# A change to a kernel

A Trainium2 kernel in raw Bass. Each change is traced through the code before it is run; then its result is given, and at the end why.

## The inputs

From the reference program:

~~~python
kernel_name = 'mk_adaln_ffn_d4_seqx_r8_2e5187'
~~~

The reference program's inputs, by name, type and shape:

~~~text
x: float32 [64, 32, 512]
cond_128: float32 [64, 128]
fside_S_0: float32 [32]
L0_cond_weight: float32 [32, 8, 9]
L0_cond_c_weight: float32 [32, 128]
L0_ffn_base_W: float32 [512, 512]
L0_ffn_gate_W: float32 [28, 512]
L0_ffn_lora_A: float32 [28, 8, 512]
L0_ffn_lora_B: float32 [28, 512, 8]
L1_cond_W0: float32 [128, 128]
L1_cond_b0: float32 [128]
L1_cond_W1: float32 [128, 128]
L1_cond_b1: float32 [128]
L1_cond_W2: float32 [128, 8]
L1_cond_b2: float32 [8]
L1_cond_weight: float32 [8, 32, 32, 1]
L1_cond_bias_k: float32 [8, 32]
L1_ffn_w: float32 [512, 512]
L1_ffn_b: float32 [512]
L2_cond_W0: float32 [128, 128]
L2_cond_b0: float32 [128]
L2_cond_W1: float32 [128, 128]
L2_cond_b1: float32 [128]
L2_cond_W2: float32 [128, 8]
L2_cond_b2: float32 [8]
L2_cond_weight: float32 [8, 32, 32, 1]
L2_cond_bias_k: float32 [8, 32]
L2_ffn_W_gate: float16 [1792, 512]
L2_ffn_W_up: float16 [1792, 512]
L2_ffn_W_down: float16 [512, 1792]
L3_cond_W0: float32 [128, 128]
L3_cond_b0: float32 [128]
L3_cond_W1: float32 [128, 128]
L3_cond_b1: float32 [128]
L3_cond_W2: float32 [128, 8]
L3_cond_b2: float32 [8]
L3_cond_weight: float32 [8, 32, 32, 1]
L3_cond_bias_k: float32 [8, 32]
L3_ffn_gate_w: float32 [513, 3]
L3_ffn_gate_b: float32 [3]
L3_ffn_w1: float32 [3, 512, 512]
L3_ffn_b1: float32 [3, 512]
L3_ffn_w2: float32 [3, 512, 512]
L3_ffn_b2: float32 [3, 512]
~~~

## The kernel

This version passes the check below. Parts that the changes do not touch are left out, as marked.

~~~python
from contextlib import ExitStack
import concourse.bass as bass
from concourse import mybir
F32 = mybir.dt.float32
F32R = mybir.dt.float32r
I32 = mybir.dt.int32
BF16 = mybir.dt.bfloat16
U32 = mybir.dt.uint32
ALU = mybir.AluOpType
ACT = mybir.ActivationFunctionType
AX = mybir.AxisListType
P = 128
BATCH, CH, D = 64, 32, 512
BPT = P // CH
TILES = BATCH // BPT
# ... lines 16 to 18 left out
KT = D // P
TAPS, CONV_GROUPS = 9, 4
PH = 4
# ... lines 22 to 24 left out
ER = E0 * RANK
HB = ER // 2
LORA_SCALE = 2.0
MIX = 8
MIXC = 132
HID = 128
COND_LAYERS = 3
AGW = CH * CH
AGB = AGW + CH
# ... lines 34 to 39 left out
FT = D // P
VIS = int(CH * 0.3)
LAG2, HSLOTS = 2, 3
SLOTS, SINGLE, EARLY = BATCH // BPT, 14, 10
# ... lines 44 to 50 left out
class Chain:
    def __init__(self, eng, sem):
        self.eng, self.sem, self.base, self.k = eng, sem, 0, 0
    def begin(self, base):
        self.base, self.k = base, 0
    def link(self, ins):
        self.k += 1
        ins.then_inc(self.sem, 1)
        self.eng.wait_ge(self.sem, self.base + self.k)
# ... lines 60 to 64 left out
def build(nc, x_rows, x_taps, cond_t, fside, cw_t, conv_w, l0_w, l0_ga, l0_lb,
          mlp_w01, mlp_w2, mlp_b01, mlp_b2, mix_w, l1_w, l1_b,
          wg, wu, wd, gate_w, gate_w_last, gate_b, w1, b1, w2, b2, out):
    with ExitStack() as ctx:
        def sb(name, shape, dt, stack=ctx):
            return stack.enter_context(nc.sbuf_tensor(name, shape, dt))
        def sem(name):
            return ctx.enter_context(nc.semaphore(name))
# ... lines 73 to 76 left out
        aggd = nc.dram_tensor("aggd", [COND_LAYERS * BATCH, AGB], F32, kind="Internal").ap()
# ... lines 78 to 95 left out
        ones = sb("ones", [P, P], F32)
# ... lines 97 to 101 left out
        with ExitStack() as st:
            conv_raw = sb("conv_raw", [P, SHIFTS, P], F32, st)
            ga_raw = sb("ga_raw", [P, KT, ER + E0], F32, st)
            w0_raw = sb("w0_raw", [P, KT, D], F32, st)
            lb_raw = sb("lb_raw", [HB, 2, D], F32, st)
            w1_raw = sb("w1_raw", [P, KT, D], F32, st)
            wq_rows = sb("wq_rows", [P, KT, D], BF16, st)
            condt = sb("condt", [P, BATCH], F32, st)
            cw4 = sb("cw4", [P, P], F32, st)
            fs4 = sb("fs4", [P, 1], F32, st)
            mw01 = sb("mw01", [P, COND_LAYERS, 2, HID], F32, st)
# ... lines 113 to 129 stand in the diff
        wur = sb("wur", [P, MT * D], F32R)
        with ExitStack() as st:
            wda = sb("wda", [P, W1_AT + 8 * D * 2], F32R, st)
        with ExitStack() as st:
# ... lines 134 to 137 left out
        with ExitStack() as st:
# ... lines 139 to 163 left out
            gah = sb("gah", [P, KT, ER + E0], F32R, st)
            gal = sb("gal", [P, KT, ER + E0], F32R, st)
            w0h = sb("w0h", [P, KT, D], F32R, st)
            w0l = sb("w0l", [P, KT, D], F32R, st)
            lbh = sb("lbh", [HB, 2, D], F32R, st)
# ... lines 169 to 211 left out
        rt = sb("rt", [P, 200], F32)
# ... lines 213 to 221 left out
        bank = [ctx.enter_context(nc.psum_tensor(f"bank{i}", [P, 512], F32)) for i in range(8)]
        p_cv, p_tt, p_gh, p_c1, p_qt, p_y1 = bank[0], bank[1], bank[2], bank[4], bank[5], bank[6]
        p_ga, p_ht = p_gh[:, 0:ER + E0], p_gh[0:HB, 256:512]
        p_y0 = (bank[3], bank[7])
# ... lines 226 to 232 stand in the diff
        s_m1, s_g1, s_at, s_att, s_atc, s_agc = (
            sem(f"s_{n}") for n in "m1 g1 at att atc agc".split())
        s_sw, s_wqf, s_wqr, s_wqt, s_wqc = (sem(f"s_{n}") for n in "sw wqf wqr wqt wqc".split())
        ch_set = sem("ch_set")
        d_tap, d_xin, d_st1 = ([sem(f"d_{n}{i}") for i in range(2)] for n in "tap xin st1_".split())
        (s_taph, s_tapl, s_cv, s_cvs, s_tt, s_t0h, s_t0l, s_ga, s_gd, s_ge, s_hm, s_ht, s_hth, s_htl, s_base, s_y0,
         s_x1, s_x1h, s_x1l, s_x1b, s_bdf, s_bdh, s_bdl, s_cd1, s_c1, s_qb, s_qt, s_qtc, s_y1, s_yt, s_x2) = (
            sem(f"s1_{n}") for n in ("taph tapl cv cvs tt t0h t0l ga gd ge hm ht hth htl base y0 "
                                     "x1 x1h x1l x1b bdf bdh bdl cd1 c1 qb qt qtc y1 yt x2").split())
        ch_gate, ch_q = sem("ch_gate"), sem("ch_q")
        d_xc = [sem(f"d_xc{i}") for i in range(2)]
        d_bias, d_xres, d_st = sem("d_bias"), sem("d_xres"), sem("d_st")
        s_xch, s_xclp, s_xcld, s_gf, s_gh, s_gl, s_cond, s_tf, s_th, s_tld, s_tlp, s_res, s_tr2, s_te2 = (
            sem(f"s2_{n}") for n in "xch xclp xcld gf gh gl cond tf th tld tlp res tr2 te2".split())
        d_w2, d_raw = sem("d_w2"), sem("d_raw")
        d_late = [sem(f"d_late{i}") for i in range(2)]
        s_w3, s_w4 = sem("s_w3"), sem("s_w4")
        s_gate, s_up, s_sil, s_hf, s_hh, s_hl, s_down = (sem(f"s2_{n}") for n in "gate up sil hf hh hl down".split())
        d_b1, d_b2, d_tsd, d_gsd = (sem(f"d3_{n}") for n in "b1 b2 tsd gsd".split())
        d_gb, d_out = ([sem(f"d3_{n}{i}") for i in range(2)] for n in "gb out".split())
        d_gt, d_gg = [sem(f"d3_gt{i}") for i in range(3)], [sem(f"d3_gg{i}") for i in range(4)]
        (s_k, s_x3h, s_x3l, s_c3, s_te, s_lg, s_rsum, s_dd, s_ee, s_miss, s_gates, s_cls, s_clsd, s_ranks,
         s_hot, s_perm, s_idx) = (sem(f"r_{n}") for n in ("k x3h x3l c3 te lg rsum dd ee miss gates cls clsd ranks "
                                                         "hot perm idx").split())
        (s_xt, s_xth, s_xtl, s_pre, s_s1, s_f1, s_f2, s_hw, s_tr, s_hth3, s_htl3, s_dn, s_out) = (
            sem(f"s3_{n}") for n in "xt xth xtl pre s1 f1 f2 hw tr hth htl dn out".split())
        d_end, s_prod = sem("d3_end"), sem("s3_prod")
        ch_rt, ch_b, ch_xb = sem("ch_rt"), sem("ch_b"), sem("ch_xb")
        block = ctx.enter_context(nc.Block())
        @block.sync
        def _(sp):
# ... lines 264 to 273 left out
                sp.dma_start(xd[t], xo[:, t % 2]).then_inc(d_st1[t % 2], 16)
            load_tap(0)
            sp.dma_start(condt[:], cond_t).then_inc(d_cond, 16)
# ... lines 277 to 286 stand in the diff
            sp.dma_start(b1b[:], l1_b.partition_broadcast(P)).then_inc(d_b1b, 16)
            load_tap(2)
            sp.dma_start(gwb[:], gate_w_last.partition_broadcast(P)).then_inc(d_l3, 16)
            sp.dma_start(gbb[:], gate_b.partition_broadcast(P)).then_inc(d_l3, 16)
            def store_agg(l):
                sp.wait_ge(s_agc, 3 * (l + 1))
                sp.dma_start(aggd[l * BATCH:(l + 1) * BATCH, :], aggs[:, l]).then_inc(d_agg, 16)
            def tables(l):
                sp.wait_ge(d_agg, 16 * (l + 1))
                mixed = aggd[l * BATCH:(l + 1) * BATCH, :].rearrange("(t b) n -> b t n", b=BPT)
                for b in range(BPT):
                    rows = slice(CH * b, CH * (b + 1))
                    dst = ag1[rows] if l == 0 else ag23[rows, (l - 1) * TILES:l * TILES]
                    sp.dma_start(dst, mixed[b, :, 0:AGW].rearrange("t (i o) -> i t o", i=CH)).then_inc(d_tab, 16)
                for b in range(BPT):
                    rows = slice(CH * b, CH * (b + 1))
                    sp.dma_start(bcol23[rows, (l - 1) * TILES:l * TILES] if l else bcol1[rows],
                                 mixed[b, :, AGW:AGB].rearrange("t o -> o t"),
# ... lines 305 to 316 left out
            def load_bias():
                sp.dma_start(bias23[:].rearrange("p (b o) -> p b o", o=CH),
                             aggd[BATCH:GT * BPT + BATCH, AGW:AGB].partition_broadcast(P)).then_inc(d_bias, 16)
# ... lines 320 to 389 left out
            rows = [sp.value_load(idx[CH * q:CH * q + 1, SLOTS - 1:SLOTS], min_val=0, max_val=(BATCH - 1) * CH) for q in (0, 1)]
# ... lines 391 to 393 left out
            for q, at in zip((0, 1), rows):
                sp.dma_start(out.rearrange("t p d -> (t p) d")[bass.ds(at, CH), :],
                             ob[CH * q:CH * (q + 1), (SLOTS - 1) % 2]).then_inc(d_end, 16)
            sp.wait_ge(d_end, 16 * BPT)
        @block.gpsimd
        def _(pool):
            nc.gpsimd.memset(ident[:], 0.0).then_inc(s_const, 1)
            nc.gpsimd.memset(mask4[:], 1.0).then_inc(s_const, 1)
            nc.gpsimd.memset(first[:], 0.0).then_inc(s_const, 1)
            nc.gpsimd.memset(ones[:], 1.0).then_inc(s_const, 1)
            nc.gpsimd.iota(iota[:], [[1, E0]], base=0, channel_multiplier=0,
                           allow_small_or_imprecise_dtypes=True).then_inc(s_const, 1)
            pool.wait_ge(s_const, 5)
            nc.gpsimd.affine_select(out=ident[:], in_=ident[:], compare_op=ALU.not_equal, fill=1.0, base=0,
                                    pattern=[[-1, P]], channel_multiplier=1).then_inc(s_const, 1)
            nc.gpsimd.affine_select(out=mask4[:], in_=mask4[:], compare_op=ALU.is_ge, fill=0.0, base=0,
                                    pattern=[[-CH, BPT]], channel_multiplier=1).then_inc(s_const, 1)
            nc.gpsimd.affine_select(out=first[:].rearrange("p (b c) -> p b c", c=CH),
                                    in_=first[:].rearrange("p (b c) -> p b c", c=CH), compare_op=ALU.not_equal,
                                    fill=1.0, base=0, pattern=[[-CH, BPT], [0, CH]], channel_multiplier=1).then_inc(s_const, 1)
# ... lines 414 to 420 stand in the diff
                        dst[:, n].rearrange("p (b o) -> p b o", b=BPT),
                        table[:, n:n + 1, :].to_broadcast([P, BPT, CH]),
                        mask4[:].unsqueeze(2).to_broadcast([P, BPT, CH]), ALU.mult)
                return ins
            def tap_lo(t):
                pool.wait_ge(s_taph, t + 1)
                nc.gpsimd.tensor_tensor(tapl[:], tap[:, t % 2], taph[:].bitcast(F32), ALU.subtract).then_inc(s_tapl, 1)
            def x1_lo(t):
                pool.wait_ge(s_x1h, t + 1)
                nc.gpsimd.tensor_tensor(x1l[:], x1[:], x1h[:].bitcast(F32), ALU.subtract).then_inc(s_x1l, 1)
            def diag_lo(t):
                pool.wait_ge(s_bdh, t + 1)
                nc.gpsimd.tensor_tensor(bd1l[:, t % 2], bd1f[:, t % 2], bd1h[:, t % 2].bitcast(F32),
                                        ALU.subtract).then_inc(s_bdl, 1)
# ... lines 435 to 456 left out
            def diag_rest(n):
                pool.wait_ge(s_gh, n + 1)
                nc.gpsimd.tensor_tensor(bdl[:], bdf[:], bdh[:].bitcast(F32), ALU.subtract).then_inc(s_gl, 1)
            def x_lo(c, j):
                pool.wait_ge(s_xch, c * GT + j + 1)
                nc.gpsimd.tensor_tensor(xcl[:, j % 2], xc[:, j % 2], xch[:, j % 2].bitcast(F32), ALU.subtract).then_inc(s_xclp, 1)
            def t_lo():
                for kt in (0, 2):
                    pool.wait_ge(s_th, kt + 1)
                    nc.gpsimd.tensor_tensor(tl[:, kt], tf[:, kt], th[:, kt].bitcast(F32), ALU.subtract).then_inc(s_tlp, 1)
            W2_COLS = KT * M2 // W2_CHUNKS
            def load_w2(q, matrices):
                cols = slice(q * W2_COLS, (q + 1) * W2_COLS)
                for dst, src in matrices:
                    pool.dma_start(dst[:, cols], src[:, cols]).then_inc(d_w2, 16)
            def step(t):
                x1_lo(t - 1)
                diag_lo(t - 1)
                if t + 2 < TILES:
                    tap_lo(t + 2)
# ... lines 477 to 486 left out
                if t == 2:
                    pool.wait_ge(d_agg, 16 * COND_LAYERS)
                    pool.wait_ge(s_wqt, 4)
                    pool.wait_ge(s_w0l, KT)
                    pool.wait_ge(s_gas, 2)
                    pool.wait_ge(s_lbs, 2)
                    pool.wait_ge(s_atc, 1)
# ... lines 494 to 511 stand in the diff
                nc.gpsimd.tensor_scalar(w1_raw[:, k], w1_raw[:, k], wsc[:, 2, k:k + 1], MAGIC, ALU.mult, ALU.add).then_inc(s_wqf, 1)
            x1_lo(0)
            diag_tile(0)
            diag_lo(0)
            tap_lo(3)
# ... lines 517 to 526 left out
            def split3(e):
                at = W1_AT + e * 8 * D
                for half in range(2):
                    done = 8 * e + 4 * half
                    if done:
                        pool.wait_ge(s_w3, done)
# ... lines 533 to 537 left out
                    for k in range(2):
                        hi = slice(at + (2 * half + k) * D, at + (2 * half + k + 1) * D)
                        lo = slice(hi.start + KT * D, hi.stop + KT * D)
                        pool.wait_ge(s_w3, done + k + 1)
                        nc.gpsimd.tensor_tensor(wda[:, lo], raw3[:, k], wda[:, hi].bitcast(F32), ALU.subtract).then_inc(s_w3, 1)
            LATE_W = ([("w2", n) for n in range(6)] + [x for k in range(KT) for x in (("w2", 6 + k), ("w1", k))]
                      + [("w2", 10), ("w2", 11)])
            def late_load(n):
                kind, k = LATE_W[n]
                src = w2[:, k // FT, k % FT] if kind == "w2" else w1[:, 2, k]
                pool.dma_start(raw3[:, n % 2], src).then_inc(d_late[n % 2], 16)
            def late_split(n):
# ... lines 550 to 559 left out
                nc.gpsimd.tensor_tensor(lo, raw3[:, n % 2], hi.bitcast(F32), ALU.subtract).then_inc(s_w4, 1)
# ... lines 561 to 563 left out
            def constants():
# ... lines 565 to 578 left out
                def blocks(m, op, base, step, channel):
                    view = m[:].rearrange("p (b c) -> p b c", c=CH)
                    return nc.gpsimd.affine_select(out=view, in_=view, compare_op=op, fill=0.0, base=base,
                                                   pattern=[[step, BPT], [0, CH]], channel_multiplier=channel).then_inc(s_k, 1)
                blocks(mvis, ALU.is_ge, 0, -CH, 1)
                blocks(mtxt, ALU.is_ge, -VIS, -CH, 1)
                nc.gpsimd.affine_select(out=selw[:, 60:64], in_=selw[:, 60:64], compare_op=ALU.not_equal, fill=1.0, base=0,
                                        pattern=[[-CH, BPT]], channel_multiplier=1).then_inc(s_k, 1)
                nc.gpsimd.affine_select(out=low[:], in_=low[:], compare_op=ALU.is_ge, fill=0.0, base=-1,
                                        pattern=[[1, BATCH]], channel_multiplier=-1).then_inc(s_k, 1)
# ... lines 589 to 591 left out
            def x3_lo(c, j):
                pool.wait_ge(s_x3h, c * GT + j + 1)
                nc.gpsimd.tensor_tensor(xcl[:, j % 2], xres[:, j], xch[:, j % 2].bitcast(F32), ALU.subtract).then_inc(s_x3l, 1)
# ... lines 595 to 688 left out
        def _(act):
# ... lines 690 to 694 left out
            def tap_hi(t):
                act.wait_ge(d_tap[t % 2], 16 * (t // 2 + 1))
                if t >= 1:
                    act.wait_ge(s_cv, t)
                nc.scalar.activation(taph[:], tap[:, t % 2], ACT.Copy).then_inc(s_taph, 1)
            def conv_out(t):
                act.wait_ge(s_cv, t + 1)
                if t >= 1:
                    act.wait_ge(s_tt, t)
                for b in range(BPT):
                    ins = nc.scalar.activation(cvf[:, b], p_cv[:, b * P:(b + 1) * P], ACT.Identity,
                                               bias=biasb[:, t * BPT + b:t * BPT + b + 1])
                ins.then_inc(s_cvs, 1)
            def t0_hi(t):
                act.wait_ge(s_tt, t + 1)
                if t >= 1:
                    act.wait_ge(s_base, t)
                nc.scalar.activation(t0h[:].rearrange("p a n -> p (a n)"), p_tt[:], ACT.Copy).then_inc(s_t0h, 1)
# ... lines 713 to 735 stand in the diff
            def mixed(l):
                act.wait_ge(s_att, l + 2)
                for src, c0, c1_ in ((bank[5], 0, 3), (bank[6], 3, 6), (bank[4], 6, 8)):
                    nc.scalar.activation(aggs[:, l, c0 * MIXC:c1_ * MIXC], src[0:BATCH, 0:(c1_ - c0) * MIXC], ACT.Copy).then_inc(s_agc, 1)
            def x1_hi(t):
# ... lines 741 to 743 left out
                nc.scalar.activation(x1h[:], x1[:], ACT.Copy).then_inc(s_x1h, 1)
            def diag_hi1(t):
# ... lines 746 to 748 left out
                nc.scalar.activation(bd1h[:, t % 2], bd1f[:, t % 2], ACT.Copy).then_inc(s_bdh, 1)
            def gate_exp(t):
                act.wait_ge(s_gd, t + 1)
                nc.scalar.activation(gs[:, 4:5], gs[:, 3:4], ACT.Exp).then_inc(s_ge, 1)
            def integers_t(t):
# ... lines 754 to 756 left out
                nc.scalar.activation(qt[:].rearrange("p a n -> p (a n)"), p_qt[:].bitcast(BF16)[:, 0:D],
                                     ACT.Copy).then_inc(s_qtc, 1)
            def hidden_hi(t):
# ... lines 760 to 762 left out
                nc.scalar.activation(hts[:, 0].rearrange("p b n -> p (b n)"), p_ht, ACT.Copy).then_inc(s_hth, 1)
# ... lines 764 to 770 left out
            def x_hi(c, j, k, wait_cond=True):
# ... lines 772 to 774 left out
                nc.scalar.activation(xch[:, j % 2], xc[:, j % 2], ACT.Copy).then_inc(s_xch, 1)
            def diag_hi(n):
                act.wait_ge(s_gf, n + 1)
                nc.scalar.activation(bdh[:], bdf[:], ACT.Copy).then_inc(s_gh, 1)
            def t_hi():
                for kt in range(KT):
                    act.wait_ge(s_tf, kt + 1)
                    nc.scalar.activation(th[:, kt], tf[:, kt], ACT.Copy).then_inc(s_th, 1)
            def t_hi_p(c):
                for kt in range(KT):
                    act.wait_ge(s_tr2, (c - 1) * KT + kt + 1)
                    nc.scalar.activation(th[:, kt], p_pre[kt][:], ACT.Copy).then_inc(s_th, 1)
# ... lines 787 to 797 left out
            def step(t):
                x1_hi(t - 1)
                diag_hi1(t - 1)
                gate_exp(t)
                if t + 1 < TILES:
                    conv_out(t + 1)
                if t + 2 < TILES:
                    tap_hi(t + 2)
# ... lines 806 to 812 left out
                if t + 1 < TILES:
                    t0_hi(t + 1)
                if t < TILES - 1:
# ... lines 816 to 841 stand in the diff
            conv_out(2)
            mixed(2)
            tap_hi(3)
            t0_hi(2)
# ... lines 846 to 857 left out
            def x3_hi(c, j):
# ... lines 859 to 863 left out
                nc.scalar.activation(xch[:, j % 2], xres[:, j], ACT.Copy).then_inc(s_x3h, 1)
            def x3_last_hi(k):
# ... lines 866 to 868 left out
                nc.scalar.activation(xlh[:], xres[:, GT - 1 - k], ACT.Copy).then_inc(s_x3h, 1)
# ... lines 870 to 880 left out
            def route_exp(c):
                act.wait_ge(s_dd, c + 1)
                nc.scalar.activation(rt[:, EE:EE + 8], rt[:, DD:DD + 8], ACT.Exp).then_inc(s_ee, 1)
# ... lines 884 to 889 left out
            for s in range(GROUPS):
                c = s - 1
                for m in range(MT):
# ... lines 893 to 903 left out
                    nc.scalar.activation(hh[:, m % HSLOTS], hf[:, m % 2], ACT.Copy).then_inc(s_hh, 1)
# ... lines 905 to 925 left out
            def tokens_hi(t):
# ... lines 927 to 929 left out
                nc.scalar.activation(xch[:, t % 2], bank[3][:], ACT.Copy).then_inc(s_xth, 1)
            def hidden3_hi(p):
# ... lines 932 to 934 left out
                nc.scalar.activation(hth[:, p % 2], bank[7 - p % 2][:], ACT.Copy).then_inc(s_hth3, 1)
            def functions(p):
# ... lines 937 to 942 left out
                if kind in "AB1":
                    nc.scalar.activation(f2[:, p % 2], s1[:, p % 2], ACT.Gelu).then_inc(s_f2, 1)
            def bias_products(t):
# ... lines 946 to 950 left out
                if t < SINGLE:
                    act.wait_ge(s_idx, 1 if t < EARLY else 2)
                    lacks = flags(act.value_load(meta[0:1, t:t + 1], min_val=0, max_val=2))
                    rows_ = [b2c[:, bass.ds(lacks[0] * D, D)], b2c[:, bass.ds(2 * D - lacks[1] * D, D)]]
                    gates = (GF, GS)
                else:
                    rows_, gates = [b2c[:, e * D:(e + 1) * D] for e in range(E3)], (A0, G1, G2)
                if t:
                    act.wait_ge(ch_xb, BIAS_SUMS[t])
                for dst, src, g in zip(prods, rows_, gates):
                    nc.scalar.activation(dst, src, ACT.Copy, scale=xgg[:, t % 4, g:g + 1]).then_inc(s_prod, 1)
# ... lines 962 to 985 left out
            rows = [act.value_load(idx[CH * q:CH * q + 1, SLOTS - 1:SLOTS], min_val=0, max_val=(BATCH - 1) * CH) for q in (2, 3)]
# ... lines 987 to 989 left out
            for q, at in zip((2, 3), rows):
                act.dma_start(out.rearrange("t p d -> (t p) d")[bass.ds(at, CH), :],
                              ob[CH * q:CH * (q + 1), (SLOTS - 1) % 2]).then_inc(d_end, 16)
            act.wait_ge(d_end, 16 * BPT)
        @block.vector
        def _(dve):
# ... lines 996 to 1001 stand in the diff
            v.tensor_tensor(gal[:], ga_raw[:], gah[:].bitcast(F32), ALU.subtract).then_inc(s_gas, 1)
            def t0_lo(t):
# ... lines 1004 to 1011 stand in the diff
            def softmax_one():
                dve.wait_ge(s_m1, 2 * COND_LAYERS + 2)
                dve.wait_ge(d_mlp, 64)
                logits = bank[4][0:BATCH, 0:COND_LAYERS * MIX].rearrange("p (l k) -> p l k", k=MIX)
                chain.link(v.tensor_tensor(att[:], logits, mb2[:], ALU.add))
                chain.link(v.tensor_reduce(attm[:, 0, :], att[:], AX.X, ALU.max))
                v.tensor_tensor(att[:], att[:], rows(0), ALU.subtract).then_inc(s_at, 1)
            def softmax_two():
                dve.wait_ge(s_g1, 2 * COND_LAYERS + 2)
# ... lines 1021 to 1031 stand in the diff
                dve.wait_ge(ch_gate, t * GATE_LINKS + k)
            def quant_done(t, k):
                dve.wait_ge(ch_q, t * QUANT_LINKS + k)
            def row_sum_0(t):
# ... lines 1036 to 1042 left out
            def absmax(t):
                dve.wait_ge(s_c1, t + 1)
                v.tensor_reduce(sx[:, 0:1], c1[:], AX.X, ALU.max, apply_absolute_value=True).then_inc(ch_q, 1)
# ... lines 1046 to 1051 left out
            def rounded(t):
                quant_done(t, 3)
                v.tensor_scalar(c1[:], c1[:], sx[:, 2:3], MAGIC, ALU.mult, ALU.add).then_inc(ch_q, 1)
            def integers(t):
# ... lines 1056 to 1058 left out
                v.tensor_scalar(qb[:], c1[:], MAGIC, QMAX, ALU.subtract, ALU.min).then_inc(s_qb, 1)
# ... lines 1060 to 1065 left out
            def hidden_lo(t):
                dve.wait_ge(s_hth, t + 1)
                v.tensor_tensor(hts[:, 1].rearrange("p b n -> p (b n)"), p_ht,
                                hts[:, 0].rearrange("p b n -> p (b n)").bitcast(F32), ALU.subtract).then_inc(s_htl, 1)
            def gating(t, q):
# ... lines 1071 to 1079 left out
                v.tensor_tensor(gs[:, 3:4], mx8[:, 1:2], mx8[:, 0:1], ALU.subtract).then_inc(s_gd, 1)
# ... lines 1081 to 1087 left out
            def gated(t):
# ... lines 1089 to 1102 left out
                v.tensor_tensor(hm[:].rearrange("p (e r) -> p e r", r=RANK),
                                p_ga[:, 0:ER].rearrange("p (e r) -> p e r", r=RANK),
                                g0[:, 2].unsqueeze(2).to_broadcast([P, E0, RANK]), ALU.mult).then_inc(s_hm, 1)
            def weight_scales():
                dve.wait_ge(d_w1, 16)
                chain.link(v.tensor_reduce(wsc[:, 0, :], w1_raw[:], AX.X, ALU.max, apply_absolute_value=True))
                chain.link(v.tensor_scalar(wsc[:, 1, :], wsc[:, 0, :], 1.0 / QMAX, QEPS, ALU.mult, ALU.max))
# ... lines 1110 to 1124 left out
                        v.tensor_copy(wq[:, k], bank[6 - k // 2][:].bitcast(BF16)[:, (k % 2) * D:(k % 2 + 1) * D]).then_inc(s_wqc, 1)
                if t >= 2:
                    scaled_back(t - 2)
            def weight_integers():
# ... lines 1129 to 1146 stand in the diff
            def quantised(t):
                absmax(t)
                scale(t)
                inverse(t)
                rounded(t)
                integers(t)
            def x_lo(c, tiles=(2, 3)):
                for j in tiles:
                    dve.wait_ge(s_xch, c * GT + j + 1)
                    v.tensor_tensor(xcl[:, j % 2], xc[:, j % 2], xch[:, j % 2].bitcast(F32), ALU.subtract).then_inc(s_xcld, 1)
            def t_rows():
                dve.wait_ge(s_cond, GT)
                dve.wait_ge(d_bias, 16)
                def lo(kt):
                    dve.wait_ge(s_th, kt + 1)
                    v.tensor_tensor(tl[:, kt], tf[:, kt], th[:, kt].bitcast(F32), ALU.subtract).then_inc(s_tld, 1)
# ... lines 1163 to 1167 left out
            def t_lo_p(c):
                for kt in range(KT):
                    dve.wait_ge(s_th, c * KT + kt + 1)
                    v.tensor_tensor(tl[:, kt], p_pre[kt][:], th[:, kt].bitcast(F32), ALU.subtract).then_inc(s_tld, 1)
            def residual(c, done, value):
                dve.wait_ge(done, value)
# ... lines 1174 to 1191 left out
            def logits(c, k, experts=range(E3)):
# ... lines 1193 to 1200 left out
                if E3 - 1 in experts:
                    v.tensor_reduce(rt[:, ABS + j:ABS + j + 1], tf[:, j], AX.X, ALU.add, apply_absolute_value=True).then_inc(s_lg, 1)
# ... lines 1203 to 1214 left out
            def others(c):
# ... lines 1216 to 1222 left out
                v.tensor_tensor(rt[:, DD:DD + 8].rearrange("p (q j) -> p q j", q=2),
                                rt[:, TMP + 36:TMP + 44].rearrange("p (q j) -> p q j", q=2),
                                col(TMP + 28).unsqueeze(1).to_broadcast([P, 2, GT]), ALU.subtract).then_inc(s_dd, 1)
                a0, b0, c0 = (col(LL + 12 + GT * e) for e in range(E3))
# ... lines 1227 to 1309 left out
            def indices(ph):
# ... lines 1311 to 1313 left out
                part = idf[:, 0, 0:n * BPT].rearrange("p (t q) -> p t q", q=BPT)
# ... lines 1315 to 1365 left out
            def hidden3_lo(p):
                dve.wait_ge(s_hth3, p + 1)
                v.tensor_tensor(htl[:, p % 2], bank[7 - p % 2][:], hth[:, p % 2].bitcast(F32), ALU.subtract).then_inc(s_htl3, 1)
# ... lines 1369 to 1444 left out
        def _(pe):
            mm = nc.tensor.matmul
            def conv(t):
                pe.wait_ge(s_tapl, t + 1)
                if t >= 1:
                    pe.wait_ge(s_cvs, t)
                n = 0
                for s in range(SHIFTS):
                    for w, x in parts((cvh[:, s], cvl[:, s]), (taph[:, :, s:s + P], tapl[:, :, s:s + P])):
                        last = mm(p_cv[:].rearrange("p (b n) -> p b n", b=BPT), w, x, start=(n == 0), stop=(n == 3 * SHIFTS - 1))
                        n += 1
                last.then_inc(s_cv, 1)
            def positions(t):
                pe.wait_ge(s_cvs, t + 1)
                if t >= 1:
                    pe.wait_ge(s_t0l, t)
                both = p_tt[:].rearrange("p (a b c) -> p a b c", a=PH, b=BPT)
                for b in range(BPT):
                    last = nc.tensor.transpose(both[:, :, b], cvf[:, b], ident[:])
                last.then_inc(s_tt, 1)
            def keep_busy(n):
# ... lines 1466 to 1486 stand in the diff
                    last = mm(bank[4][0:BATCH, l * MIX:(l + 1) * MIX], hid2[:, l], mw2[:, l], start=True, stop=True)
                last.then_inc(s_m1, 1)
# ... lines 1489 to 1505 stand in the diff
                for k in range(PH):
                    if ready:
                        pe.wait_ge(ready, k + 1)
                    for x, w in ((t0h, weights[0]), (t0h, weights[1]), (t0l, weights[0])):
                        last = mm(dst, x[:, k], w[:, k, :], start=(n == 0), stop=(stop and n == 3 * PH - 1),
# ... lines 1511 to 1513 left out
            def router(t):
                pe.wait_ge(s_t0l, t + 1)
                if t == 0:
                    pe.wait_ge(s_gas, 2)
                else:
                    pe.wait_ge(s_htl, t)
                features(p_ga, (gah, gal), True).then_inc(s_ga, 1)
            def base(t):
                if t >= 2:
                    pe.wait_ge(s_x1, t - 1)
                features(p_y0[t % 2][:], (w0h, w0l), False, None if t else s_w0l).then_inc(s_base, 1)
            def hidden(t):
                pe.wait_ge(s_hm, t + 1)
                if t >= 1:
                    pe.wait_ge(s_htl, t)
                for b in range(2):
                    last = nc.tensor.transpose(p_ht[:, b * P:(b + 1) * P], hm[:, b * HB:(b + 1) * HB], ident[:])
                last.then_inc(s_ht, 1)
            def lora(t):
                pe.wait_ge(s_htl, t + 1)
                if t == 0:
                    pe.wait_ge(s_lbs, 2)
                for b in range(2):
                    for n, (x, w) in enumerate(parts((hts[:, 0, b], hts[:, 1, b]), (lbh[:, b], lbl[:, b]))):
                        last = mm(p_y0[t % 2][:], x, w, start=False, stop=(b == 1 and n == 2), skip_group_check=True)
                last.then_inc(s_y0, 1)
# ... lines 1540 to 1558 left out
            def linear1(t):
# ... lines 1560 to 1562 left out
                for k in range(KT):
                    last = mm(p_y1[:], qt[:, k], wq[:, k], start=(k == 0), stop=(k == KT - 1))
                last.then_inc(s_y1, 1)
            def weights_t():
                pe.wait_ge(s_wqr, KT)
                pe.wait_ge(s_agc, 9)
                for k in range(KT):
                    for o in range(KT):
                        last = nc.tensor.transpose(bank[6 - k // 2][:].bitcast(BF16)[:, (k % 2) * D + o * P:(k % 2) * D + (o + 1) * P],
                                                   wq_rows[:, o, k * P:(k + 1) * P], identb[:])
# ... lines 1573 to 1580 stand in the diff
                    conv(t + 1)
                if t == 1:
                    mixed(2)
# ... lines 1584 to 1595 stand in the diff
                if t == 1:
                    weights_t()
# ... lines 1598 to 1604 stand in the diff
                for j in tiles:
                    if j < 2:
                        pe.wait_ge(s_xclp, j + 1)
                    else:
                        pe.wait_ge(s_xcld, j - 1)
                    for kt in (0, 1, 3, 2):
                        if j == 0 and kt == 2 and last_tile:
                            pe.wait_ge(s_htl, TILES)
                        cols = slice(kt * P, (kt + 1) * P)
                        xp = (xch[:, j % 2, cols], xcl[:, j % 2, cols])
                        for n, (x, w) in enumerate(parts(xp, (bdh[:, j], bdl[:, j]))):
                            last = mm(p_pre[kt][:, j * P:(j + 1) * P], x, w, start=(n == 0), stop=(n == 2))
# ... lines 1617 to 1683 left out
            def router_sums(c):
# ... lines 1685 to 1688 left out
                mm(ps[:, 32:44], first[:], rt[:, LL:LL + 12], start=True, stop=True).then_inc(s_rsum, 1)
# ... lines 1690 to 1850 left out
def kernel(**inputs):
# ... lines 1852 to 1866 left out
    for s in range(PH):
        for j in range(SHIFTS):
            for p in range(PH):
                if 0 <= PH * j + s - p < TAPS:
                    for g in range(CONV_GROUPS):
                        o = slice(g * gc, (g + 1) * gc)
                        conv_w[s, o, j, p, o] = w[o, :, PH * j + s - p].T
    lora_a = v["L0_ffn_lora_A"].reshape(ER, D)
    names = [f"L{l}_cond_" for l in (1, 2, 3)]
    host = {
        "x_rows": v["x"].reshape(TILES, P, D),
        "x_taps": x_taps,
        "cond_t": v["cond_128"].T,
        "fside": _np.tile(v["fside_S_0"], PH).reshape(P, 1),
        "cw_t": _np.tile(v["L0_cond_c_weight"].T, (1, PH)),
        "conv_w": conv_w.reshape(P, SHIFTS, P),
        "l0_w": v["L0_ffn_base_W"].reshape(D, P, PH).transpose(1, 2, 0),
        "l0_ga": _np.concatenate([lora_a, v["L0_ffn_gate_W"]]).reshape(ER + E0, P, PH).transpose(1, 2, 0),
        "l0_lb": v["L0_ffn_lora_B"].transpose(0, 2, 1).reshape(2, HB, D).transpose(1, 0, 2),
        "mlp_w01": _np.stack([_np.stack([v[n + "W0"], v[n + "W1"]], 1) for n in names], 1),
        "mlp_w2": _np.stack([v[n + "W2"] for n in names], 1),
        "mlp_b01": _np.stack([_np.stack([v[n + "b0"], v[n + "b1"]], 1) for n in names], 1),
        "mlp_b2": _np.stack([v[n + "b2"] for n in names]),
# ... lines 1890 to 1896 stand in the diff
        "wu": by_unit(v["L2_ffn_W_up"]),
        "wd": tiled(v["L2_ffn_W_down"].T).reshape(P, MT * D),
        "gate_w": v["L3_ffn_gate_w"][:D].T,
        "gate_w_last": v["L3_ffn_gate_w"][D],
        "gate_b": v["L3_ffn_gate_b"],
        "w1": v["L3_ffn_w1"].reshape(E3, KT, P, D).transpose(2, 0, 1, 3),
        "b1": v["L3_ffn_b1"],
# ... lines 1904 to 1909 stand in the diff
        a = _np.ascontiguousarray(host[name])
        arrays[f"in_{name}_dram"] = a
        args.append(nc.dram_tensor(f"in_{name}_dram", a.shape, _mybir.dt.from_np(a.dtype), kind="ExternalInput").ap())
# ... lines 1913 to 1915 left out
    return r.results[0]["out_0_dram"].reshape(BATCH, CH, D)
~~~

## The check

Each version is built for the chip and then run in the instruction-level simulator with its race detector on. The run must end, and the outputs must be finite and agree with the reference within bounds. A version can fail by a data race, a semaphore race, a deadlock, NaN or inf, wrong values, a read of memory that it has not written, or a refusal by the build. The simulator fills memory that was never written with NaN and refuses most reads of bytes that still belong to an earlier tile. The race detector takes semaphore waits and drains, with what follows from them, as order. Queue order serves between TensorE's matmuls and transposes, except in the row-tile case below; on another engine it does not order a compute instruction's write after an earlier compute instruction's read, whatever the distance. It also counts as data races, when nothing orders them, two engines on one PSUM bank and 32-partition quadrant, reads included; two matmuls from different row tiles of one tiling mode into one bank and quadrant; and two Pool instructions in which different Q7 cores both read or both write the same 16 partitions, the cores being counted from each operand's start partition. A wait on an engine's compute instruction covers its earlier compute instructions. Most reads of SBUF or PSUM bytes last written under another tensor's name are refused, padding included.

## Change 1, to the kernel above

~~~diff
--- before.py
+++ after.py
@@ -113,17 +113,18 @@
             mw2 = sb("mw2", [P, COND_LAYERS, MIX], F32, st)
             mb01 = sb("mb01", [P, COND_LAYERS, 2], F32, st)
             mb2 = sb("mb2", [BATCH, COND_LAYERS, MIX], F32, st)
-            mixr = sb("mixr", [BATCH, COND_LAYERS, MIXC], F32, st)
-            mixh = sb("mixh", [BATCH, COND_LAYERS, MIXC], F32R, st)
-            mixl = sb("mixl", [BATCH, COND_LAYERS, MIXC], F32R, st)
-            mix3 = sb("mix3", [3 * MIX, AGB // MIXC, COND_LAYERS, MIXC], F32R, st)
+            mixr = sb("mixr", [3 * CH, COND_LAYERS, 3 * MIXC], F32, st)
+            mixh = sb("mixh", [3 * CH, COND_LAYERS, 3 * MIXC], F32R, st)
+            mix3 = sb("mix3", [3 * CH, COND_LAYERS, 3 * MIXC], F32R, st)
+            minus = sb("minus", [3 * CH, 3 * MIX], F32, st)
+            minus1 = sb("minus1", [3 * CH, 1], F32, st)
             hid1 = sb("hid1", [P, COND_LAYERS, BATCH], F32, st)
             hid2 = sb("hid2", [P, COND_LAYERS, BATCH], F32, st)
             att = sb("att", [BATCH, COND_LAYERS, MIX], F32, st)
             atte = sb("atte", [BATCH, COND_LAYERS, MIX], F32, st)
             attm = sb("attm", [BATCH, 3, COND_LAYERS], F32, st)
-            att3 = sb("att3", [BATCH, COND_LAYERS, 3, MIX], F32R, st)
-            attt = sb("attt", [3 * MIX, COND_LAYERS, BATCH], F32R, st)
+            att3 = sb("att3", [BATCH, COND_LAYERS, 3, CH], F32R, st)
+            attt = sb("attt", [3 * CH, COND_LAYERS, BATCH], F32R, st)
             aggs = sb("aggs", [BATCH, COND_LAYERS, AGB], F32, st)
             wsc = sb("wsc", [P, 3, KT], F32, st)
         wgr = sb("wgr", [P, MT * D], F32R)
@@ -226,7 +227,7 @@
         p_acc, p_pre = bank[4:8], bank[0:4]
         d_cond, d_mlp, d_mix, d_conv, d_ga, d_w0, d_lb, d_w1, d_l3 = (
             sem(f"d_{n}") for n in "cond mlp mix conv ga w0 lb w1 l3".split())
-        s_mix, d_mst = sem("s_mix"), sem("d_mst")
+        s_mix, s_w0p = sem("s_mix"), sem("s_w0p")
         d_sw, d_swb, d_agg, d_tab, d_b1b = (sem(f"d_{n}") for n in "sw swb agg tab b1b".split())
         s_const, s_junk = sem("s_const"), sem("s_junk")
         s_cvw, s_gas, s_w0s, s_w0l, s_lbs = (sem(f"s_{n}") for n in "cvw gas w0s w0l lbs".split())
@@ -277,10 +278,11 @@
             sp.dma_start(cw4[:], cw_t).then_inc(d_cond, 16)
             sp.dma_start(fs4[:], fside).then_inc(d_cond, 16)
             sp.dma_start(ga_raw[:], l0_ga).then_inc(d_ga, 16)
-            sp.dma_start(mixr[:], mix_w).then_inc(d_mix, 16)
+            sp.dma_start(mixr[:, 0], mix_w[:, 0]).then_inc(d_mix, 16)
             sp.dma_start(w0_raw[:], l0_w).then_inc(d_w0, 16)
             load_tap(1)
             sp.dma_start(lb_raw[:], l0_lb).then_inc(d_lb, 16)
+            sp.dma_start(mixr[:, 1:], mix_w[:, 1:]).then_inc(d_mix, 16)
             load_xin(0)
             sp.dma_start(w1_raw[:], l1_w).then_inc(d_w1, 16)
             load_xin(1)
@@ -414,7 +416,11 @@
             pool.wait_ge(s_const, 8)
             nc.gpsimd.affine_select(out=mask4[:], in_=mask4[:], compare_op=ALU.is_ge, fill=0.0, base=CH - 1,
                                     pattern=[[CH, BPT]], channel_multiplier=-1).then_inc(s_const, 1)
-            pool.wait_ge(s_const, 9)
+            nc.gpsimd.memset(minus[:], 0.0).then_inc(s_const, 1)
+            pool.wait_ge(s_const, 10)
+            nc.gpsimd.affine_select(out=minus[:].rearrange("p (g k) -> p g k", k=MIX),
+                                    in_=minus[:].rearrange("p (g k) -> p g k", k=MIX), compare_op=ALU.not_equal,
+                                    fill=-1.0, base=-MIX, pattern=[[-CH, 3], [-1, MIX]], channel_multiplier=1).then_inc(s_const, 1)
             def block_diag(dst, table):
                 for n in range(dst.shape[1]):
                     ins = nc.gpsimd.tensor_tensor(
@@ -494,18 +500,20 @@
                 load_w2((t - 2) // 2, ((wgr, wg), (wur, wu)) if t % 2 else ((wda, wd),))
                 x_after_1(t - 2)
             tap_lo(0)
-            def stack_rows(r, part):
-                pool.dma_start(mix3[r * MIX:(r + 1) * MIX].rearrange("k c l n -> k c (l n)"),
-                               part.rearrange("q l n -> q (l n)")).then_inc(d_mst, 16)
+            def rounded(dst, src, done):
+                nc.gpsimd.tensor_scalar(dst, src, 1.0, 1.0, ALU.mult, ALU.mult).then_inc(done, 1)
+            pool.wait_ge(d_ga, 16)
+            rounded(gah[:], ga_raw[:], s_gas)
             pool.wait_ge(d_mix, 16)
-            nc.gpsimd.tensor_scalar(mixh[:], mixr[:], 1.0, 1.0, ALU.mult, ALU.mult).then_inc(s_mix, 1)
-            pool.wait_ge(s_mix, 1)
-            stack_rows(0, mixh[:])
-            stack_rows(2, mixh[:])
+            rounded(mixh[:, 0], mixr[:, 0], s_mix)
+            tap_lo(1)
+            pool.wait_ge(d_w0, 16)
+            rounded(w0h[:, 2], w0_raw[:, 2], s_w0p)
+            rounded(w0h[:, 3], w0_raw[:, 3], s_w0p)
             pool.wait_ge(s_mix, 2)
-            stack_rows(1, mixl[:])
-            tap_lo(1)
-            pool.wait_ge(s_lbs, 2)
+            pool.wait_ge(s_hm, 1)
+            pool.wait_ge(d_mix, 32)
+            rounded(mixh[:, 1:], mixr[:, 1:], s_mix)
             tap_lo(2)
             pool.wait_ge(s_sw, 1)
             for k in range(KT):
@@ -713,23 +721,23 @@
             tap_hi(0)
             act.wait_ge(d_conv, 16)
             nc.scalar.activation(cvh[:], conv_raw[:], ACT.Copy).then_inc(s_cvw, 1)
+            act.wait_ge(s_const, 4)
+            nc.scalar.activation(rt[:, 192:193], ones[:, 0:1], ACT.Gelu)
             act.wait_ge(s_m1, 1)
             act.wait_ge(d_cond, 48)
             nc.scalar.activation(biasb[:], bank[7][:, 0:BATCH], ACT.Identity, bias=fs4[:]).then_inc(s_g1, 1)
+            act.wait_ge(s_g1, 1)
+            conv_out(0)
             act.wait_ge(d_mlp, 64)
             act.wait_ge(s_m1, COND_LAYERS + 1)
             for l in range(COND_LAYERS):
                 nc.scalar.activation(hid1[:, l], bank[5][:, l * BATCH:(l + 1) * BATCH], ACT.Gelu,
                                      bias=mb01[:, l, 0:1]).then_inc(s_g1, 1)
-            act.wait_ge(d_ga, 16)
-            nc.scalar.activation(gah[:], ga_raw[:], ACT.Copy).then_inc(s_gas, 1)
-            act.wait_ge(s_g1, 1)
-            conv_out(0)
+            t0_hi(0)
             act.wait_ge(s_m1, 2 * COND_LAYERS + 1)
             for l in range(COND_LAYERS):
                 nc.scalar.activation(hid2[:, l], bank[6][:, l * BATCH:(l + 1) * BATCH], ACT.Gelu,
                                      bias=mb01[:, l, 1:2]).then_inc(s_g1, 1)
-            t0_hi(0)
             tap_hi(1)
             def w0_hi(k):
                 nc.scalar.activation(w0h[:, k], w0_raw[:, k], ACT.Copy).then_inc(s_w0s, 1)
@@ -816,26 +824,24 @@
                     mixed1(t - 1)
                 if t == 9:
                     diag_hi(0)
+            act.wait_ge(s_at, 1)
+            nc.scalar.activation(atte[:], att[:], ACT.Exp).then_inc(s_g1, 1)
             act.wait_ge(d_w0, 16)
             w0_hi(0)
+            gate_exp(0)
             w0_hi(1)
-            act.wait_ge(s_at, 1)
-            nc.scalar.activation(atte[:], att[:], ACT.Exp).then_inc(s_g1, 1)
-            gate_exp(0)
-            w0_hi(2)
-            w0_hi(3)
-            act.wait_ge(d_lb, 16)
-            nc.scalar.activation(lbh[:], lb_raw[:], ACT.Copy).then_inc(s_lbs, 1)
             conv_out(1)
             act.wait_ge(s_const, 9)
             nc.scalar.activation(identb[:], ident[:], ACT.Copy).then_inc(s_atc, 1)
             act.wait_ge(s_att, 1)
-            nc.scalar.activation(attt[:].rearrange("k l b -> k (l b)"), bank[5][0:3 * MIX, 0:COND_LAYERS * BATCH],
+            nc.scalar.activation(attt[:].rearrange("k l b -> k (l b)"), bank[5][0:3 * CH, 0:COND_LAYERS * BATCH],
                                  ACT.Copy).then_inc(s_atc, 1)
+            act.wait_ge(d_lb, 16)
+            nc.scalar.activation(lbh[:], lb_raw[:], ACT.Copy).then_inc(s_lbs, 1)
             t0_hi(1)
-            tap_hi(2)
             hidden_hi(0)
             mixed(0)
+            tap_hi(2)
             mixed(1)
             gate_exp(1)
             x1_hi(0)
@@ -996,6 +1002,9 @@
             v = nc.vector
             chain = Chain(dve, ch_set)
             v.memset(junk[:], 1.0).then_inc(s_junk, 1)
+            v.memset(att3[:].bitcast(F32), 0.0)
+            dve.wait_ge(s_const, 11)
+            chain.link(v.tensor_reduce(minus1[:], minus[:], AX.X, ALU.add))
             dve.wait_ge(s_cvw, 1)
             v.tensor_tensor(cvl[:], conv_raw[:], cvh[:].bitcast(F32), ALU.subtract).then_inc(s_cvw, 1)
             dve.wait_ge(s_gas, 1)
@@ -1004,8 +1013,11 @@
                 dve.wait_ge(s_t0h, t + 1)
                 v.tensor_tensor(t0l[:].rearrange("p a n -> p (a n)"), p_tt[:], t0h[:].rearrange("p a n -> p (a n)").bitcast(F32),
                                 ALU.subtract).then_inc(s_t0l, 1)
-            dve.wait_ge(s_mix, 1)
-            v.tensor_tensor(mixl[:], mixr[:], mixh[:].bitcast(F32), ALU.subtract).then_inc(s_mix, 1)
+            def mix_rows(part, done):
+                dve.wait_ge(s_mix, done)
+                v.scalar_tensor_tensor(mix3[:, part], mixh[:, part].bitcast(F32), minus1[:], mixr[:, part], ALU.mult,
+                                       ALU.add).then_inc(s_mix, 1)
+            mix_rows(slice(0, 1), 1)
             t0_lo(0)
             def rows(n):
                 return attm[:, n, :].unsqueeze(2).to_broadcast([BATCH, COND_LAYERS, MIX])
@@ -1021,11 +1033,16 @@
                 chain.link(v.tensor_reduce(attm[:, 1, :], atte[:], AX.X, ALU.add))
                 chain.link(v.reciprocal(attm[:, 2, :], attm[:, 1, :]))
                 chain.link(v.tensor_tensor(att[:], atte[:], rows(2), ALU.mult))
-                chain.link(v.tensor_copy(att3[:, :, 0], att[:]))
-                v.tensor_copy(att3[:, :, 1], att3[:, :, 0].bitcast(F32))
-                v.tensor_tensor(att3[:, :, 2], att[:], att3[:, :, 0].bitcast(F32), ALU.subtract).then_inc(s_at, 1)
+                every = att[:].unsqueeze(2).to_broadcast([BATCH, COND_LAYERS, 3, MIX])
+                chain.link(v.tensor_copy(att3[:, :, :, 0:MIX], every))
+                v.tensor_copy(att3[:, :, :, MIX:2 * MIX], every)
+                v.tensor_tensor(att3[:, :, :, 2 * MIX:3 * MIX], every, att3[:, :, :, 0:MIX].bitcast(F32),
+                                ALU.subtract).then_inc(s_at, 1)
             def w0_lo(k):
-                dve.wait_ge(s_w0s, k + 1)
+                if k < 2:
+                    dve.wait_ge(s_w0s, k + 1)
+                else:
+                    dve.wait_ge(s_w0p, k - 1)
                 v.tensor_tensor(w0l[:, k], w0_raw[:, k], w0h[:, k].bitcast(F32), ALU.subtract).then_inc(s_w0l, 1)
             GATE_LINKS, QUANT_LINKS = 9, 4
             def gate_done(t, k):
@@ -1129,18 +1146,17 @@
                 for k in range(KT):
                     dve.wait_ge(s_wqf, k + 1)
                     v.tensor_scalar(wq_rows[:, k], w1_raw[:, k], MAGIC, QMAX, ALU.subtract, ALU.min).then_inc(s_wqr, 1)
-            w0_lo(0)
-            w0_lo(1)
             softmax_one()
+            softmax_two()
             gating(0, None)
-            softmax_two()
-            w0_lo(2)
-            w0_lo(3)
+            for k in range(KT):
+                w0_lo(k)
             gated(0)
             dve.wait_ge(s_lbs, 1)
             v.tensor_tensor(lbl[:], lb_raw[:], lbh[:].bitcast(F32), ALU.subtract).then_inc(s_lbs, 1)
             hidden_lo(0)
             t0_lo(1)
+            mix_rows(slice(1, COND_LAYERS), 3)
             weight_scales()
             for t in range(1, TILES):
                 step(t)
@@ -1466,21 +1482,21 @@
                 for _ in range(n):
                     mm(bank[3][:], junk[:].bitcast(BF16)[:, 0:P], junk[:].bitcast(BF16)[:, 0:512], start=True, stop=True)
             pe.wait_ge(s_junk, 1)
-            keep_busy(15)
+            keep_busy(14)
+            pe.wait_ge(s_cvw, 2)
+            conv(0)
             pe.wait_ge(d_cond, 48)
             mm(bank[7][:, 0:BATCH], cw4[:], condt[:], start=True, stop=True).then_inc(s_m1, 1)
             pe.wait_ge(d_mlp, 64)
             for l in range(COND_LAYERS):
                 mm(bank[5][:, l * BATCH:(l + 1) * BATCH], mw01[:, l, 0], condt[:], start=True, stop=True).then_inc(s_m1, 1)
-            pe.wait_ge(s_cvw, 2)
-            conv(0)
+            keep_busy(4)
+            pe.wait_ge(s_const, 9)
+            positions(0)
             pe.wait_ge(s_g1, COND_LAYERS + 1)
             for l in range(COND_LAYERS):
                 mm(bank[6][:, l * BATCH:(l + 1) * BATCH], mw01[:, l, 1], hid1[:, l], start=True, stop=True).then_inc(s_m1, 1)
             keep_busy(4)
-            pe.wait_ge(s_const, 9)
-            positions(0)
-            keep_busy(5)
             def scores():
                 pe.wait_ge(s_g1, 2 * COND_LAYERS + 1)
                 for l in range(COND_LAYERS):
@@ -1489,17 +1505,17 @@
             def mixing_weights():
                 pe.wait_ge(s_at, 2)
                 for l in range(COND_LAYERS):
-                    last = nc.tensor.transpose(bank[5][0:3 * MIX, l * BATCH:(l + 1) * BATCH],
+                    last = nc.tensor.transpose(bank[5][0:3 * CH, l * BATCH:(l + 1) * BATCH],
                                                att3[:, l].rearrange("b r k -> b (r k)").bitcast(F32), ident[0:BATCH, 0:BATCH])
                 last.then_inc(s_att, 1)
             def mixed(l):
-                pe.wait_ge(d_mst, 48)
+                pe.wait_ge(s_mix, 2 if l == 0 else 4)
                 pe.wait_ge(s_atc, 2)
                 if l > 0:
                     pe.wait_ge(s_agc, 3 * l)
-                for dst, c0, c1_ in ((bank[5], 0, 3), (bank[6], 3, 6), (bank[4], 6, 8)):
-                    last = mm(dst[0:BATCH, 0:(c1_ - c0) * MIXC].rearrange("b (c n) -> b c n", n=MIXC), attt[:, l],
-                              mix3[:, c0:c1_, l], start=True, stop=True)
+                for g, (dst, n) in enumerate(((bank[5], 3), (bank[6], 3), (bank[4], 2))):
+                    rows_ = slice(g * CH, g * CH + 3 * MIX)
+                    last = mm(dst[0:BATCH, 0:n * MIXC], attt[rows_, l], mix3[rows_, l, 0:n * MIXC], start=True, stop=True)
                 last.then_inc(s_att, 1)
             def features(dst, weights, stop, ready=None):
                 n = 0
@@ -1573,8 +1589,6 @@
                     last.then_inc(s_wqt, 1)
             def step(t):
                 router(t)
-                if t == 0:
-                    scores()
                 if t == 1:
                     mixed(1)
                 if t + 1 < TILES:
@@ -1584,12 +1598,8 @@
                 base(t)
                 if t >= 2:
                     integers_t(t - 2)
-                if t == 0:
-                    mixing_weights()
                 if t + 1 < TILES:
                     positions(t + 1)
-                if t == 0:
-                    mixed(0)
                 hidden(t)
                 if t >= 1:
                     mix1(t - 1)
@@ -1598,7 +1608,17 @@
                 if t >= 2:
                     linear1(t - 2)
                 lora(t)
-            for t in range(TILES - 1):
+            scores()
+            keep_busy(3)
+            router(0)
+            conv(1)
+            mixing_weights()
+            base(0)
+            positions(1)
+            mixed(0)
+            hidden(0)
+            lora(0)
+            for t in range(1, TILES - 1):
                 step(t)
             def cond(tiles, last_tile=False):
                 pe.wait_ge(s_gl, 1)
@@ -1890,7 +1910,7 @@
         "mix_w": _np.concatenate([
             _np.stack([v[n + "weight"][..., 0].transpose(0, 2, 1).reshape(MIX, AGW) for n in names], 1),
             _np.stack([v[n + "bias_k"] for n in names], 1)], 2).reshape(
-                MIX, COND_LAYERS, AGB // MIXC, MIXC).swapaxes(1, 2).reshape(BATCH, COND_LAYERS, MIXC),
+                MIX, COND_LAYERS, AGB),
         "l1_w": tiled(v["L1_ffn_w"]),
         "l1_b": v["L1_ffn_b"],
         "wg": by_unit(v["L2_ffn_W_gate"]),
@@ -1904,6 +1924,13 @@
         "w2": v["L3_ffn_w2"].reshape(E3, FT, P, D).transpose(2, 0, 1, 3),
         "b2": v["L3_ffn_b2"],
     }
+    rows = host["mix_w"]
+    host["mix_w"] = _np.zeros((3, CH, COND_LAYERS, 3 * MIXC), rows.dtype)
+    for g in range(3):
+        part = rows[:, :, 3 * g * MIXC:3 * (g + 1) * MIXC]
+        for r in range(3):
+            host["mix_w"][g, r * MIX:(r + 1) * MIX, :, :part.shape[2]] = part
+    host["mix_w"] = host["mix_w"].reshape(3 * CH, COND_LAYERS, 3 * MIXC)
     nc = _bacc.Bacc("TRN2", target_bir_lowering=False, num_devices=1)
     arrays, args = {}, []
     for name in _ORDER:
~~~

### Trace

1. The hunks in order.
   - Staging: `mixr`, `mixh` and `mix3` become [96, 3, 396], `mixl` goes, `minus` and `minus1` are new, `att3` and `attt` widen to 3*32.
   - Semaphores: `d_mst` becomes `s_w0p`.
   - SP: the one `mixr` load becomes two, both on `d_mix`.
   - Pool constants: `minus`, with `s_const` running to 11.
   - Pool body: `gah`, `mixh`, `w0h[2:4]` are rounded here, and the stacking DMAs go.
   - ACT: a Gelu into `rt[:, 192:193]`, and a new order of `conv_out(0)`, `t0_hi(0)`, Exp, `lbh`, `tap_hi(2)`.
   - DVE: `att3` memset, `minus1`, `mix_rows`, new `att3` copies, new order.
   - PE: new prologue order; `mixed` uses three row groups into banks 5, 6, 4; `step(0)` is unrolled.
   - Host: `mix_w` is replicated with zero padding.

2. `minus` values. The select fills -1 where p - 8 - 32g - k = 0, so at p = 8..15, 40..47 and 72..79. Each row has at most one hit among its 24 columns, so the sum is -1 there and 0 elsewhere. `mixh*minus1 + mixr` then gives mixr - mixh in rows 8..15 of each group, and mixr rounded by the F32R write in the others. `att3` columns are hi, hi, lo. The products are hi·hi, hi·lo, lo·hi, as intended.

3. Host padding. AGB = 1056, so the groups hold 396, 396 and 264 columns; the rest and rows 24..31 are zero. Banks 5 and 6 take 396 columns and bank 4 takes 264, all under 512. The ACT copies read 3*132, 3*132 and 2*132 columns, which matches.

4. `s_const` counts. Five, then three selects make 8, `mask4` makes 9, the `minus` memset 10, the select 11. Pool's wait for 10 covers `mask4`, so `block_diag` still reads finished bytes. DVE waits for 11 before the reduce. ACT waits for 4, which is the memset of `ones`. These counts agree.

5. Unwritten bytes in `att3`? The transpose reads all 96 columns of a layer, including 24..31 of each group. `v.memset(att3...)` writes them, and the linked reduce after it makes DVE wait on a later instruction, so the memset precedes the copies. The lo subtraction reads columns 0:8 after a link. The broadcast has three free dims (3, 3, 8), which fits the three-dimensional patterns that the Trainium skill's page on DVE scalar operands and state gives for tensor_tensor.

6. Row tiles. `mixed(l)` reads rows 0..23, 32..55, 64..87, three row tiles, into banks 5, 6, 4. The same g always goes to the same bank, so no two row tiles share a bank. The transposes into bank 5 are evacuated before `s_atc` reaches 2, and later layers wait for `s_agc` 3*l. No conflict.

7. Deadlock around the new Pool wait `s_hm, 1`? `gated(0)` needs `s_ga` from `router(0)`, which needs `s_t0l` 1 and `s_gas` 2. `gah` is rounded earlier on Pool, and `gal` follows on DVE. `w0_lo(2)` and `w0_lo(3)` need `s_w0p` 1 and 2, also before that wait. `softmax_two` needs `s_g1` = 1+3+3+1 = 8, met by the Exp. `conv(1)` needs `tap_lo(1)`, again before it. `positions(0)` needs `conv_out(0)`, now ahead of the hid1 Gelus on ACT. No cycle appears.

8. `s_mix`: Pool gives 1, DVE waits 1 and gives 2, Pool waits 2 and gives 3, DVE waits 3 and gives 4. PE waits 2 for layer 0 and 4 after. Each increment follows the previous by a wait, so this is ordered.

9. `d_mix`. SP runs `sp.dma_start(mixr[:, 0], mix_w[:, 0]).then_inc(d_mix, 16)`, then `w0_raw`, `load_tap(1)`, `lb_raw`, then `sp.dma_start(mixr[:, 1:], mix_w[:, 1:]).then_inc(d_mix, 16)`. Pool runs `pool.wait_ge(d_mix, 16)` and then `rounded(mixh[:, 0], mixr[:, 0], s_mix)`. Can the second load's increments help to meet that 16? They can unless the second load is issued after the first has landed. The printed SP lines between have no wait on `d_mix`, nor on `s_mix`, which would show Pool past its wait. `load_tap`'s body is left out; the second tap slot is fresh at t = 1, and no printed line ties it to this wait.

10. Does queue order settle step 9? The Trainium skill's page on DMA says that a DMA's 16 comes from up to 16 engines that finish independently, that completion is not FIFO per issuing engine, and that when two in-flight DMAs share one semaphore the lower wait can pass before the first has fully landed. With 96 partitions both loads run on 16 engines. For example, 12 increments of the first and 4 of the second make 16 while four engines' shares of `mixr[:, 0]` are outstanding. The lines in between are only issue order. Other streams here alternate semaphores, such as `d_tap[t % 2]` and `d_late[n % 2]`. So the wait for 16 is one that different increments can meet, and the read of `mixr[:, 0]` rests on it. The later wait for 32 is the full total and is sound.

11. Remaining places. Staging shrinks: `mix3` loses 7920 bytes per partition, `mixl` loses 1584, while `mixr` and `mixh` gain 3168 each and `att3` gains 864. `rt[:, 192:193]` is written by ACT after `ones`; the layout lines around `rt` are left out, so nothing is concluded there. `keep_busy` writes bank 3 ahead of `base(0)` on the same TensorE queue, whose first matmul starts afresh.

12. Weighing. Values, counts and progress close. The open fault is the intermediate wait on `d_mix` with two loads outstanding, which does not depend on data and should be met early. It should be reported as a semaphore race; the data race on `mixr[:, 0]` is its consequence. The forecast is a semaphore race.

Verdict before the run: it fails with a semaphore race (chance of passing: 14 in 100).

### Result

The version failed with a semaphore race.

~~~text
SemaphoreRace: Pool (I-322) waits for semaphore $102 d_mix >= 16, which can be met by SP (I-57) (incremented it to 16) and also by SP (I-61) (incremented it to 32): on hardware the wait may pass after either.
~~~

## Trying a fix

Step 9 found it: I-322 is Pool's wait for 16 on `d_mix`; I-57 and I-61 are SP's loads of `mixr[:, 0]` and `mixr[:, 1:]`. The second load needs ordering after the first's increments. A wait on SP does that without another semaphore.

~~~diff
--- before.py
+++ after.py
@@ -283,4 +283,5 @@
             load_tap(1)
             sp.dma_start(lb_raw[:], l0_lb).then_inc(d_lb, 16)
+            sp.wait_ge(d_mix, 16)
             sp.dma_start(mixr[:, 1:], mix_w[:, 1:]).then_inc(d_mix, 16)
             load_xin(0)
~~~

SP's wait for 16 can be met only by the first load, so the second load's increments come after all those that Pool counts. Pool's wait for 32 stays the total. SP waits on its own earlier DMA, so no cycle arises, and no semaphore is added: the declared ones, numbered on from `d_mix` at 102, come close to 256. The remaining risk is a second fault hidden in the reordered engines; a pass is likely. Chance of passing: 83 in 100.

The patched version passed the check.

The run confirms that the wait on SP closes the reported race and that the rest of change 1 passes; it was not run on a chip. It is a cure: the second load's increments now follow the first's full 16. It gives up the overlap of the two `mixr` loads, and SP's later loads, from `load_xin(0)` on, are issued after that wait too.

## Why change 1 failed

The deciding rule, from the message and the Trainium skill's page on DMA: a wait at a lower count does not show that the first transfer has landed while a second one, ordered neither after the first's increments nor after that wait, is in flight and adds to the same semaphore. The older kernel was protected because a single `mixr` load used `d_mix`, so 16 was the full total. By that page a chip could also read stale parts of `mixr[:, 0]`; not run.

The trace in hindsight. The forecast of a semaphore race was right, and by the real cause: steps 9 and 10 decide the case, and they hold.

Recounted: 1 + 3 + 3 + 1 = 8 for `s_g1`, 8 * 132 = 1056, and losses of 7920 and 1584 bytes against gains of 3168 twice and 864 all hold.

The body of `load_tap` is left out, as step 9 said; the message settles that it holds no ordering wait. Step 7 takes what `gated(0)` needs from left-out lines. The patched version keeps the rest of the change, so the closed doubts on `s_hm`, `s_mix` and the row tiles met no objection from the check.

To carry over. When several DMA loads add to one semaphore and a consumer waits at a count below their total, check that each load which that wait does not count is ordered after the wait, or after all the increments that the wait counts. A wait on the issuing engine for that full count is one way to give the second order.
